# A change to a kernel

A Trainium2 kernel in raw Bass. Each change is traced through the code before it is run; then its result is given, and at the end why.

## The inputs

From the reference program:

~~~python
kernel_name = 'mk_adaln_d1_jaxref_r4_08ee38'
~~~

The reference program's inputs, by name, type and shape:

~~~text
L0_attn_x: float32 [4, 1024, 256]
L0_attn_wq: float32 [256, 256]
L0_attn_bq: float32 [256]
L0_attn_wk: float32 [256, 256]
L0_attn_bk: float32 [256]
L0_attn_wv: float32 [256, 256]
L0_attn_bv: float32 [256]
L0_attn_wg: float32 [256, 256]
L0_attn_bg: float32 [256]
L0_attn_wo: float32 [256, 256]
L0_attn_bo: float32 [256]
L0_attn_wd: float32 [16, 256]
L0_attn_bd: float32 [16]
L0_attn_gamma: float32 [256]
L0_attn_beta: float32 [256]
L0_ffn_norm_weight: float32 [256]
L0_ffn_router_w: float32 [8, 256]
L0_ffn_sw1: float32 [256, 1024]
L0_ffn_sb1: float32 [1024]
L0_ffn_sw2: float32 [1024, 256]
L0_ffn_sb2: float32 [256]
L0_ffn_ew1: float32 [8, 256, 1024]
L0_ffn_eb1: float32 [8, 1024]
L0_ffn_ew2: float32 [8, 1024, 256]
L0_ffn_eb2: float32 [8, 256]
L0_c: float32 [4, 256]
L0_wmod: float32 [256, 1536]
~~~

## The kernel

This version passes the check below. Parts that the changes do not touch are left out, as marked.

~~~python
from contextlib import ExitStack
import numpy as np
import concourse.bass as bass
from concourse import mybir
F32 = mybir.dt.float32
BF16 = mybir.dt.bfloat16
I32 = mybir.dt.int32
U32 = mybir.dt.uint32
ALU = mybir.AluOpType
ACT = mybir.ActivationFunctionType
AX = mybir.AxisListType
P = 128
B, T, E = 4, 1024, 256
H = 16
HD = E // H
NT = B * T // P
TB = T // P
KC = E // P
NE = 8
HID = 1024
HC = HID // P
GH = 4
HG = H // GH
NG = B * HG
QH = T // 512
LN2 = float(np.log(2.0))
# ... lines 27 to 31 left out
N_EXT = 9
ROWS_FAR = ROWS_NEAR + N_EXT
STEPS = 2 * QH * TB
BLOCKS = STEPS // 2
NMAX = GH * TB * 2
# ... lines 37 to 39 left out
OPEN = 1
SLOTS = 2 * B * T + NE * P
NTILE = SLOTS // P
def constants():
    f = np.float32
    k = np.arange(T)
    inv = (1.0 / 10000.0 ** (np.arange(0, HD, 2, dtype=f) / f(HD))).astype(f)
    ang = np.arange(T, dtype=f)[:, None] * inv[None, :]
    ang = np.concatenate([ang, ang], axis=-1).astype(f)
    d = np.arange(P) % HD
    cos = np.cos(ang)[:, d].T.astype(f)
    sin = (np.sin(ang)[:, d] * np.where(d % 2 == 0, -1.0, 1.0)[None, :]).T.astype(f)
    ident = np.eye(P, dtype=f)
    relu = np.maximum(np.arange(P)[:, None] - np.arange(P)[None, :], 0).astype(f)
    before = (np.arange(P)[:, None] < np.arange(P)[None, :]).astype(f)
    same_head = (np.arange(P)[:, None] // HD == np.arange(P)[None, :] // HD).astype(f) / f(HD)
# ... lines 56 to 62 stand in the diff
    place = np.broadcast_to((np.arange(2 * NT) + 1).astype(f), (P, 2 * NT)).copy()
# ... lines 64 to 70 stand in the diff
    def __init__(self, eng, sem, alone=None):
        self.eng, self.sem, self.n, self.base, self.alone = eng, sem, 0, 0, alone
    def start(self, base):
        self.base, self.n = base, 0
# ... lines 75 to 78 left out
    def apart(self, ins):
        self.n += 1
        ins.then_inc(self.sem, 1)
        self.eng.wait_ge(self.sem, self.alone(self.eng, self.base + self.n))
def build(nc, a, out, dbg=None, upto=99):
    ctx = ExitStack()
    with ctx:
        def sb(name, shape, dt=F32):
            return ctx.enter_context(nc.sbuf_tensor(name, shape, dt))
        def sem(name):
            return ctx.enter_context(nc.semaphore(name))
# ... lines 90 to 100 stand in the diff
        yS = dram("yS", [2 * B * T + SLOTS, E])
        bank = [ctx.enter_context(nc.psum_tensor(f"bank{i}", [P, 512], F32)) for i in range(4, 8)]
        score_ps = [ctx.enter_context(nc.psum_tensor(f"score{i}", [P, 2, 512], F32)) for i in range(2)]
        low = [score_ps[0][:, 0, :], score_ps[0][:, 1, :], score_ps[1][:, 0, :], score_ps[1][:, 1, :]]
        hib = [t[:, :] for t in bank]
        max_ps = hib[0:2]
        out_ps = hib[2:4]
# ... lines 108 to 116 left out
        smallT = sb("smallT", [P, 56 + NE * HC])
# ... lines 118 to 125 left out
        LDb = sb("LDb", [P, B * H])
        def region(e, k, n, dt=F32):
            ap = W[:, :, :, :].rearrange("p e w x -> p (e w x)")[:, e * 4096 + k:e * 4096 + k + n]
            return ap if dt == F32 else ap.bitcast(dt)
        stackQ = [region(4 + i, 0, 2048, BF16).rearrange("p (h t) -> p h t", h=GH) for i in range(4)]
        stackK = [region(4 + i, 2048, 2048, BF16).rearrange("p (h t) -> p h t", h=GH) for i in range(4)]
# ... lines 132 to 145 left out
        csT = sb("csT", [P, 2, T])
# ... lines 147 to 152 left out
        NTr = region(6, 0, 2048).rearrange("p (c t) -> p c t", c=KC)
        sw1 = region(6, 2048, 2048).rearrange("p (c h) -> p c h", c=KC)
        HT = region(7, 0, 4096).rearrange("p (c t) -> p c t", c=HC)
        GT2 = OT
# ... lines 157 to 163 stand in the diff
        st3 = sb("st3", [P, 4, 6])
        mvf = sb("mvf", [P, KC, 2])
        gst = sb("gst", [P, KC, 2])
        q3 = sb("q3", [P, 8, KC])
        stx = sb("stx", [P, TB, 6])
        mvx = sb("mvx", [P, TB, 2])
        q8 = sb("q8", [P, 8, TB])
        LG = sb("LG", [P, NT, NE])
# ... lines 172 to 191 stand in the diff
        Dec = [region(2, 2048 + 512 * i, 512).rearrange("p (h t) -> p h t", h=GH) for i in range(2)]
        Os = [region(3, 512 * i, 512) for i in range(2)]
        mp = sb("mp", [P, NMAX])
        mc = sb("mc", [P, NMAX // 2])
# ... lines 196 to 210 left out
        eidx = region(5, 0, 256).rearrange("p (t e) -> p t e", e=NE)
        before = region(5, 256, P)
        tile_no = region(5, 384, NTILE)
        lane = region(5, 1680, P)
        place = region(5, 1808, 2 * NT).rearrange("p (k t) -> p k t", k=2)
        part = region(5, 1872, 1)
        spare = region(4, 3640, NTILE)
        TC = 8
        one_a = [region(5, 2048 + 512 * i, 512, BF16).rearrange("p (j x) -> p j x", j=TC) for i in range(4)]
        one_b = [x.bitcast(BF16).rearrange("p (j v x) -> p j v x", j=TC, v=2) for x in
                 (region(5, 512, 576), region(5, 1088, 576), misc[:, :, :].rearrange("p k e -> p (k e)")[:, 0:576],
# ... lines 222 to 237 left out
        Xg = [misc[:, i, :] for i in range(2)]
        XT = [misc[:, 2 + i, :].rearrange("p (c t) -> p c t", c=KC) for i in range(2)]
# ... lines 240 to 242 left out
        s_cst = sem("constants_loaded")
# ... lines 244 to 247 left out
        s_wtr = sem("weights_transposed")
        s_wev = sem("weights_copied")
# ... lines 250 to 253 left out
        s_dve = sem("dve_chain")
# ... lines 255 to 259 left out
        s_proj = sem("projection_made")
        s_qkev = sem("qk_copied")
        s_vev = sem("v_copied")
# ... lines 263 to 274 left out
        s_zb = sem("decay_z")
        s_e16 = sem("decay_exp")
        s_pd = sem("decay_pd")
        s_ld = sem("log_decay")
        s_qe = sem("decay_rows")
        s_qeo = sem("decay_rows_stored")
        s_ldo = sem("log_decay_stored")
        s_ldb = sem("log_decay_loaded")
        s_kx = sem("key_rows_loaded")
        s_stk = [sem(f"stack_loaded{i}") for i in range(4)]
# ... lines 285 to 350 left out
        s_out = sem("x_stored")
        s_c5 = sem("dve_chain5")
        s_c4 = sem("rows_chain")
# ... lines 354 to 360 stand in the diff
                if eng not in count_reg:
                    count_reg[eng] = eng.alloc_register(f"count{len(count_reg)}")
                eng.reg_add(count_reg[eng], count, 0)
                count = count_reg[eng]
            eng.wait_ge(s_ones, 1)
            return count
# ... lines 367 to 369 left out
        def _(sp):
            for opened in (s_ldo, s_pout, s_gout, s_vout, s_qeo, s_od[0], s_od[1], s_mrow):
                sp.nop().then_inc(opened, OPEN)
            def first(dst, src):
                sp.dma_start(dst, src).then_inc(s_w, 16)
            def cst(dst, src):
                sp.dma_start(dst, src, allow_slow_non_contiguous=True).then_inc(s_cst, 16)
# ... lines 377 to 380 left out
            first(wdn[0:H, :], a["L0_attn_wd"])
            first(rwn[0:NE, :], a["L0_ffn_router_w"])
            first(ebn[0:NE * HC, :], a["L0_ffn_eb1"].rearrange("e (c p) -> (e c) p", p=P))
            for i, w in enumerate(("wq", "wk", "wv", "wg", "wo")):
# ... lines 385 to 388 left out
            for i, w in enumerate(("bq", "bk", "bg", "gamma", "beta")):
                col = (0, 2, 4, 8, 10)[i]
                cst(fcol[:, col:col + KC], a["L0_attn_" + w].rearrange("(c p) -> p c", p=P))
            cst(cosT, a["c_cos"])
# ... lines 393 to 398 stand in the diff
            cst(head_avg[:, :], a["c_head"])
            cst(sb1c[:, :], a["L0_ffn_sb1"].rearrange("(c p) -> p c", p=P))
            load_x(2)
            load_x(3)
            with sp.Fori(0, B) as b:
                for c in range(4):
                    w, oc = c // 2, c % 2
                    sp.wait_ge(s_p3, OPEN + 4 * b + c + 1)
                    sp.dma_start(qkS[bass.ds(b, 1), w, :, P * oc:P * oc + P, :].rearrange("o k p t -> p (o k) t"),
                                 pb[:, c, :, :]).then_inc(s_pout, 16)
                sp.wait_ge(s_gate, OPEN + 4 * b + 4)
                for oc in range(KC):
                    sp.dma_start(gS[bass.ds(b, 1), P * oc:P * oc + P, :].rearrange("o p t -> p (o t)"),
                                 gz[:, 2 * oc:2 * oc + 2, :].rearrange("p n t -> p (n t)")).then_inc(s_gout, 16)
                sp.wait_ge(s_vev, OPEN + 4 * b + 4)
# ... lines 414 to 426 stand in the diff
            sp.wait_ge(s_qeo, OPEN + 48 * B)
            for i in range(4):
                for h in range(GH):
                    sp.dma_start(stackK[i][ROW_M:ROWS_FAR, h, :], a["c_kext"].bitcast(BF16)).then_inc(s_kx, 16)
            def load_stack(b, hg):
                for j in range(6):
                    for w, part, st in ((0, Q_PART[j], stackQ[hg]), (1, K_PART[j], stackK[hg])):
# ... lines 434 to 440 stand in the diff
                sp.wait_ge(s_mx, MSEQ * (g + 1) + 2)
                st = stackQ[place_max.hg]
                sp.dma_start(st[ROW_M:ROW_M + 1, :, :].rearrange("o h (q t) -> o (h q) t", t=P), mrow[:, :]).then_inc(s_mrow, 16)
            def store_out(b, hg, qh):
                g = base_of(b) + hg
                sp.wait_ge(s_oev, 2 * g + qh + 3)
                for i in range(GH):
                    f0 = (GH * hg + i) * HD
                    sp.dma_start(sS[bass.ds(b, 1), GH * hg + i, 512 * qh:512 * qh + 512],
                                 Os[qh][32 * i + HD:32 * i + HD + 1, :]).then_inc(s_od[qh], 16)
                    sp.dma_start(oS[bass.ds(b, 1), f0:f0 + HD, 512 * qh:512 * qh + 512].rearrange("o p t -> p (o t)"),
# ... lines 452 to 480 left out
            def load3(b):
                sp.dma_start(OT, oS[bass.ds(b, 1), :, :].rearrange("o (c p) t -> p (o c) t", p=P)).then_inc(s_ot, 16)
                for h in range(H):
                    sp.dma_start(RB[HD * (h % 8):HD * (h % 8) + HD, h // 8, :],
                                 rS[bass.ds(b, 1), h, :].broadcast_to([HD, T])).then_inc(s_rb, 16)
                sp.dma_start(GT, gS[bass.ds(b, 1), :, :].rearrange("o (c p) t -> p (o c) t", p=P)).then_inc(s_ot, 16)
            def guarded(b, last):
                for hg in range(HG):
# ... lines 489 to 494 left out
                    if last and hg == 3:
# ... lines 496 to 500 left out
                        sp.dma_start(sb2_row, a["L0_ffn_sb2"].unsqueeze(0).broadcast_to([P, E])).then_inc(s_sw, 16)
                        sp.dma_start(nw_row, a["L0_ffn_norm_weight"].unsqueeze(0).broadcast_to([P, E])).then_inc(s_sw, 16)
# ... lines 503 to 506 left out
            def body3(b, last):
# ... lines 508 to 511 left out
                sp.dma_start(nS[bass.ds(b * T, T), :].rearrange("(t p) e -> p t e", p=P), H2).then_inc(s_nst, 16)
# ... lines 513 to 525 left out
            sp.dma_start(region(5, 0, 256), a["c_eidx"]).then_inc(s_rc, 16)
            sp.dma_start(before, a["c_before"]).then_inc(s_rc, 16)
            sp.dma_start(tile_no, a["c_tile"]).then_inc(s_rc, 16)
            sp.dma_start(lane, a["c_lane"]).then_inc(s_rc, 16)
            sp.dma_start(place.rearrange("p k t -> p (k t)"), a["c_place"]).then_inc(s_rc, 16)
            sp.dma_start(part, a["c_part"]).then_inc(s_rc, 16)
            sp.dma_start(spare, a["c_spare"]).then_inc(s_rc, 16)
# ... lines 533 to 536 left out
            sp.dma_start(eb2r.rearrange("p e o -> p (e o)"),
                         a["L0_ffn_eb2"].rearrange("e o -> (e o)").unsqueeze(0).broadcast_to([P, NE * E])).then_inc(s_eb2, 16)
# ... lines 539 to 547 left out
            def load_results(b):
                for k in range(2):
                    sp.dma_start(Yb[b % 2][k], yS[(k * B + b) * T:(k * B + b) * T + T, :].rearrange("(t p) e -> p t e", p=P)).then_inc(s_yl[b % 2], 16)
# ... lines 551 to 559 left out
        def _(pool):
            g = nc.gpsimd
            for opened in (s_cosm, s_dec, s_qe):
                pool.nop().then_inc(opened, OPEN)
# ... lines 564 to 570 stand in the diff
                    pool.wait_ge(s_qkev, 8 * b + 2 * c + 2)
                    if c:
                        pool.wait_ge(s_rr, OPEN + 4 * b + c)
                    g.tensor_tensor(rope_1[:, c % 2, :], qs[:, c, :], cosT, ALU.mult).then_inc(s_cosm, 1)
                    if c:
                        pool.wait_ge(s_p1, 4 * b + c)
                        g.tensor_tensor(rope_r[:, (c - 1) % 2, :], rope_r[:, (c - 1) % 2, :], pb[:, c - 1, 0, :], ALU.subtract).then_inc(s_r1, 1)
                pool.wait_ge(s_p1, 4 * b + 4)
                g.tensor_tensor(rope_r[:, 1, :], rope_r[:, 1, :], pb[:, 3, 0, :], ALU.subtract).then_inc(s_r1, 1)
                pool.wait_ge(s_ld, b + 1)
                pool.wait_ge(s_qeo, apart(pool, OPEN + 48 * b))
                chain.apart(g.tensor_scalar(qc, qrow, lt[:, 9:10], None, ALU.mult))
                chain(g.tensor_copy(qeb[:, 3, :], qc))
# ... lines 584 to 591 stand in the diff
                done = 0
                for s in range(STEPS):
                    qh, kt, hp = s // 16, s % 16 // 2, s % 2
                    if kt // 4 == qh:
                        if s == 0:
                            pool.wait_ge(s_dect, GH * (gr + 1))
# ... lines 598 to 604 left out
            def pool3(b):
                chain.start(POOL3 + 2 * b)
                bb = bass.ds(b, 1)
                if not isinstance(b, int):
                    pool.wait_ge(s_g2e, apart(pool, OPEN + 4 * b - 4))
                chain.apart(g.tensor_tensor(gabo, rows[:, 0, bb, :].rearrange("p o e -> p (o e)"), bo_row[:, :], ALU.mult))
                xb = X[:, bass.ds(b * TB, TB), :]
                g.tensor_tensor(xb, xb, gabo.unsqueeze(1).broadcast_to([P, TB, E]), ALU.add).then_inc(s_xbo, 1)
                pool.wait_ge(s_h2, b + 1)
                chain.apart(g.tensor_tensor(gbsb, rows[:, 3, bb, :].rearrange("p o e -> p (o e)"), sb2_row, ALU.mult))
                g.tensor_tensor(xb, xb, gbsb.unsqueeze(1).broadcast_to([P, TB, E]), ALU.add).then_inc(s_xsb, 1)
            POOL3 = B * POOL_CH
# ... lines 617 to 621 left out
            def stage_indices(dst, src, tile, count):
                g.tensor_copy(dst[:, :], src[:, bass.ds(tile, 4)]).then_inc(s_gi, 1)
                pool.wait_ge(s_gi, apart(pool, count) if not isinstance(count, int) else count)
# ... lines 625 to 642 left out
            def pool5(it, last):
# ... lines 644 to 649 left out
                for u in range(4):
                    if not last:
                        if u >= 2:
                            pool.wait_ge(s_xtr, apart(pool, OPEN + 4 * it + 3 + u))
                        gather(u)
                    pool.wait_ge(s_y, apart(pool, 4 * it + u + 1))
# ... lines 656 to 662 left out
        def _(act):
# ... lines 664 to 666 left out
            act.wait_ge(s_wev, 6)
            s.activation(cE, smallT[:, 48:56].rearrange("p (c b) -> p c b", c=KC), ACT.Exp, scale=-1.0).then_inc(s_ce, 1)
            for n in range(8):
                b, half = n // 2, n % 2
                act.wait_ge(s_mod, n + 2)
                s.copy(rows[:, 2 * half:2 * half + 2, b, :], low[n % 4].rearrange("p (k e) -> p k e", k=2)).then_inc(s_rowc, 1)
            act.wait_ge(s_cst, 16 * N_CST)
            with act.Fori(0, B) as b:
                for half in range(2):
                    for fc in range(KC):
                        n = 2 * half + fc
                        act.wait_ge(s_tr, apart(act, OPEN + 4 * b + n + 1))
                        if n == 0:
                            act.wait_ge(s_proj, OPEN + 17 * b)
                            act.wait_ge(s_mean, apart(act, OPEN + b))
                            act.wait_ge(s_modc, 1)
                        s.activation(hT[:, fc, 512 * half:512 * half + 512], low[n][:, :], ACT.Identity,
                                     bias=modT[:, fc, bass.ds(b, 1)], scale=modT[:, 2 + fc, bass.ds(b, 1)],
                                     accum_out=hsum[:, 2 * fc + half:2 * fc + half + 1]).then_inc(s_hT, 1)
                def part1(c):
# ... lines 687 to 689 left out
                    s.copy(pb[:, c, 0, :], rope_r[:, c % 2, :]).then_inc(s_p1, 1)
                def part2(c):
                    act.wait_ge(s_r1, 4 * b + c + 1)
                    s.copy(pb[:, c, 1, :], rope_r[:, c % 2, :]).then_inc(s_p2, 1)
# ... lines 694 to 700 stand in the diff
                    s.activation(qs[:, c, 512 * half:512 * half + 512], hib[j % 4], ACT.Identity,
# ... lines 702 to 712 stand in the diff
                    s.activation(gz[:, j - 8, :], hib[j % 4], ACT.Silu, bias=fcol[:, 4 + oc:5 + oc]).then_inc(s_gate, 1)
                part2(1)
                part1(2)
# ... lines 716 to 725 stand in the diff
            act.wait_ge(s_vout, OPEN + 16 * B)
            act.wait_ge(s_proj, OPEN + 17 * B)
            def out_copy(gr, qh):
                act.wait_ge(s_pv, BLOCKS * gr + 8 * qh + 8 + 4)
                act.wait_ge(s_od[qh], OPEN + 128 * gr)
                s.copy(Os[qh], out_ps[qh]).then_inc(s_oev, 1)
            def act_slot(b, hg):
                gr = base_of(b) + hg
                for i in range(GH):
                    hcol = b * H + (GH * hg + i)
                    s.activation(Dec[hg % 2][:, i, :], relu_t[:, :], ACT.Exp, scale=LDb[:, bass.ds(hcol, 1)]).then_inc(s_dect, 1)
                for st in range(STEPS):
                    act.wait_ge(s_s, STEPS * gr + st + 1)
                    act.wait_ge(s_pv, BLOCKS * gr + st // 2 + 1)
                    s.activation(Pb[st % PRING], score_ps[st % 2][:, :, :], ACT.Exp).then_inc(s_exp, 1)
# ... lines 741 to 745 left out
            with act.Fori(0, B) as b:
                for hg in range(HG):
                    if hg < 2:
                        act.wait_ge(s_dec, apart(act, OPEN + 16 * base_of(b)))
                    else:
                        act.wait_ge(s_dec, apart(act, OPEN + 16 * (base_of(b) + hg - 1)))
                    act_slot(b, hg)
            def act_shared(b):
                for half in range(2):
                    for hc in range(HC):
# ... lines 756 to 759 left out
                        s.activation(HT[:, hc, :], hib[n % 2], ACT.Relu, bias=sb1c[:, hc:hc + 1]).then_inc(s_relu, 1)
            def act3b(b):
                for n in range(4):
                    act.wait_ge(s_ntr, 4 * b + n + 1)
                    half, fc = n // 2, n % 2
                    s.copy(NTr[:, fc, 512 * half:512 * half + 512], low[n]).then_inc(s_nT, 1)
# ... lines 766 to 771 left out
            s.activation(PR.rearrange("p t e -> p (t e)"), LG[:, :, :].rearrange("p t e -> p (t e)"), ACT.Exp, scale=-1.0).then_inc(s_ex4, 1)
            act_shared(B - 1)
            def x_copy(i, it, u):
# ... lines 775 to 777 left out
                s.copy(XT[u % 2].rearrange("p c t -> p (c t)"), hib[2 + u % 2][:, 0:KC * P]).then_inc(s_xT, 1)
            def relu(i, u, e):
                act.wait_ge(s_htr, apart(act, i + 1))
                if not (isinstance(i, int) and i < 2):
                    act.wait_ge(s_d, apart(act, i - 1))
                for hc in range(HC):
                    s.activation(Ht[u % 2][:, hc, :], low[2 + hc // 4][:, P * (hc % 4):P * (hc % 4) + P], ACT.Relu,
                                 bias=smallT[:, bass.ds(e * HC + 56 + hc, 1)]).then_inc(s_hr, 1)
            def act5(it, first, last):
                for u in range(4):
                    i = 4 * it + u
                    e = act.value_load(ET[0:1, bass.ds(i, 1)], min_val=0, max_val=NE - 1)
# ... lines 790 to 799 left out
            with act.Fori(0, B // 2) as ib:
                for j in range(2):
                    act.wait_ge(s_yl[j], apart(act, 32 * ib + 32))
                    for t in range(TB):
                        ins = s.activation(Yb[j][0][:, t, :], Yb[j][0][:, t, :], ACT.Identity, scale=WG[:, 0, bass.ds(2 * TB * ib + TB * j + t, 1)])
                    ins.then_inc(s_w0, 1)
        @block.vector
        def _(dve):
            v = nc.vector
            for opened in (s_p3, s_vev, s_rr, s_g2e, s_mean, s_zb, s_g2m, s_mc):
                dve.nop().then_inc(opened, OPEN)
            chain = Chain(dve, s_dve)
            for i in range(5):
                dve.wait_ge(s_wtr, i + 1)
# ... lines 814 to 819 stand in the diff
            chain(v.tensor_tensor(scT, smallT[:, 48:56].rearrange("p (c b) -> p c b", c=KC), cE, ALU.mult))
            dve.wait_ge(s_ones, 1)
            for c in range(KC):
# ... lines 823 to 832 left out
            def statistics(b):
# ... lines 834 to 837 left out
                chain(ins)
                for t in range(TB * b, TB * b + TB):
                    ins = v.bn_aggr(mv1[:, t, :], st6[:, t, :])
                chain(ins)
                chain(v.tensor_scalar(tmpA[:, tiles], mv1[:, tiles, 1], 1e-5, None, ALU.add))
                rsqrt(chain, rst1[:, tiles], tmpB[:, tiles], tmpA[:, tiles])
            statistics(0)
            dve.wait_ge(s_mod, 1)
            v.tensor_copy(modT[:, 0:2, :], hib[2][:, 0:8].rearrange("p (n b) -> p n b", n=2)).then_inc(s_dve, 1)
            chain.n += 1
            v.tensor_scalar(modT[:, 2:4, :], hib[2][:, 8:16].rearrange("p (n b) -> p n b", n=2), 1.0, None, ALU.add).then_inc(s_modc, 1)
            statistics(1)
            dve.wait_ge(s_cst, 16 * N_CST)
            chain(v.tensor_scalar(fcol[:, 0:2], fcol[:, 0:2], 0.25, None, ALU.mult))
            chain(v.memset(Vx[:, :, :, HD:32], 1.0))
            base1 = chain.n
            def normalise(b):
                for t in range(TB):
# ... lines 856 to 858 left out
                    v.tensor_scalar(xh[:, t, :], X[:, bass.ds(tt, 1), :].rearrange("p o e -> p (o e)"),
                                    mv1[:, bass.ds(tt, 1), 0], rst1[:, bass.ds(tt, 1)],
                                    ALU.subtract, ALU.mult).then_inc(s_xh, 1)
            def batch(b, base, last):
                chain.start(base)
                dve.wait_ge(s_hT, OPEN + 4 * b + 4)
                chain(v.tensor_tensor(mean2[:, :], hsum[:, 0:4:2], hsum[:, 1:4:2], ALU.add))
                v.tensor_scalar(mean2[:, :], mean2[:, :], 1.0 / T, None, ALU.mult).then_inc(s_mean, 1)
# ... lines 867 to 872 stand in the diff
                    chain(v.tensor_tensor(rope_s[:, c % 2, :], rope_s[:, c % 2, :], sinT, ALU.mult))
                    dve.wait_ge(s_cosm, OPEN + 4 * b + c + 1)
                    if c >= 2:
                        rest2(c - 2)
                        dve.wait_ge(s_p3, OPEN + 4 * b + c - 1)
                    else:
                        dve.wait_ge(s_p3, OPEN + 4 * b)
# ... lines 880 to 912 stand in the diff
            normalise(0)
            base1 = chain.n
            batch(0, base1, False)
            assert chain.n == per1
            statistics(2)
            statistics(3)
            base2 = chain.base + chain.n - per1
# ... lines 920 to 948 left out
            def invert(b0, b1, count):
                dve.wait_ge(s_sums, count)
                v.reciprocal(sums[:, b0:b1, :], sums[:, b0:b1, :]).then_inc(s_inv, 1)
            ch3 = Chain(dve, s_c3, apart)
            def front_a(b):
# ... lines 954 to 959 left out
                ch3.apart(ins)
# ... lines 961 to 966 left out
            def front_b(b):
# ... lines 968 to 970 left out
                v.tensor_copy(gst[:, :, :].rearrange("p c k -> p (c k)"), hib[0][:, 0:4]).then_inc(s_gst, 1)
                dve.wait_ge(s_gst, b + 1)
                ch3(v.tensor_tensor(q3[:, 0, :], gst[:, :, 0], gst[:, :, 0], ALU.mult))
                ch3(v.tensor_tensor(q3[:, 1, :], gst[:, :, 1], q3[:, 0, :], ALU.subtract))
# ... lines 975 to 978 left out
                ch3(v.tensor_tensor(q3[:, 4, :], fcol[:, 10:12], q3[:, 4, :], ALU.subtract))
# ... lines 980 to 985 left out
            def tail(b):
# ... lines 987 to 989 left out
                for n in range(4):
                    dve.wait_ge(s_wo, 4 * b + n + 1)
                    u = U[:, n % 2, :].rearrange("p (t e) -> p t e", t=2)
                    v.tensor_tensor(u, low[n][:, :].rearrange("p (t e) -> p t e", t=2),
                                    rows[:, 0, bass.ds(b, 1), :].broadcast_to([P, 2, E]), ALU.mult).then_inc(s_woev, 1)
                    dve.wait_ge(s_woev, 4 * b + n + 1)
                    xx = X[:, bass.ds(b * TB + 2 * n, 2), :]
# ... lines 997 to 999 left out
                ch3.apart(ins)
                for t in range(TB):
                    ins = v.bn_stats(stx[:, t, :], X[:, bass.ds(b * TB + t, 1), :].rearrange("p o e -> p (o e)"))
                ch3.apart(ins)
# ... lines 1004 to 1010 left out
                cb, sbr = (rows[:, k, bass.ds(b, 1), :].rearrange("p o e -> p (o e)") for k in (2, 1))
                for t in range(TB):
                    ins = v.scalar_tensor_tensor(H2[:, t, :], X[:, bass.ds(b * TB + t, 1), :].rearrange("p o e -> p (o e)"),
                                                 mvx[:, t, 0:1], cb, ALU.subtract, ALU.mult)
# ... lines 1015 to 1018 left out
                ch3.apart(ins)
                for t in range(TB):
                    ins = v.bn_stats(stx[:, t, :], H2[:, t, :])
                ch3.apart(ins)
# ... lines 1023 to 1034 left out
            def dve_shared(b, n0, n1):
                dve.wait_ge(s_xsb, b + 1)
                for n in range(n0, n1):
                    dve.wait_ge(s_g2, OPEN + 4 * b + n + 1)
                    u = U[:, n % 2, :].rearrange("p (t e) -> p t e", t=2)
                    v.tensor_tensor(u, hib[2 + n % 2].rearrange("p (t e) -> p t e", t=2),
                                    rows[:, 3, bass.ds(b, 1), :].broadcast_to([P, 2, E]), ALU.mult).then_inc(s_g2m, 1)
# ... lines 1042 to 1044 left out
            def dve3b(b):
                dve.wait_ge(s_lg, b + 1)
                v.tensor_copy(LG[:, bass.ds(b * TB, TB), :].rearrange("p t e -> p (t e)"), hib[3][:, 0:TB * NE]).then_inc(s_lgc, 1)
# ... lines 1048 to 1098 left out
            c5(v.reciprocal(sm, sm))
# ... lines 1100 to 1103 left out
            c5(v.tensor_copy(TOT.rearrange(flat), low[1][:, 0:NT * NE]))
# ... lines 1105 to 1107 left out
            c5(v.tensor_tensor(EXC, CUM.rearrange("p e t -> p t e"), TOT, ALU.subtract))
# ... lines 1109 to 1111 left out
            c5(v.tensor_tensor(tslot, tinc, ntf, ALU.subtract))
            c5(v.tensor_scalar(tslot, tslot, float(P), None, ALU.mult))
            c5(v.tensor_tensor(EXC, EXC, tslot.unsqueeze(1).broadcast_to([P, NT, NE]), ALU.add))
            c5(v.tensor_tensor(POS.rearrange(flat), low[0][:, 0:NT * NE], EXC.rearrange(flat), ALU.add))
# ... lines 1116 to 1127 left out
            def slot_marks(c):
# ... lines 1129 to 1132 left out
                c5(v.tensor_tensor(one_a[c % 4], lane.unsqueeze(1).broadcast_to([P, TC, P]),
                                   RF[:, k, t0:t0 + TC].unsqueeze(2).broadcast_to([P, TC, P]), ALU.is_equal))
                c5(v.tensor_tensor(ob[:, :, 1, :], tile_no.unsqueeze(1).broadcast_to([P, TC, NTILE]),
                                   QF[:, k, t0:t0 + TC].unsqueeze(2).broadcast_to([P, TC, NTILE]), ALU.is_equal))
                c5(v.tensor_scalar(ob[:, :, 0, :], ob[:, :, 1, :], part[:, 0:1], None, ALU.mult))
                v.tensor_tensor(ob[:, :, 1, :], ob[:, :, 1, :], place[:, k, t0:t0 + TC].unsqueeze(2).broadcast_to([P, TC, NTILE]), ALU.mult).then_inc(s_ob, 1)
# ... lines 1139 to 1147 left out
            c5(v.tensor_copy(sums4, low[2][:, 0:2 * NTILE]))
            c5(v.scalar_tensor_tensor(dest, sums4[:, NTILE:2 * NTILE], float(P), sums4[:, 0:NTILE], ALU.mult, ALU.add))
            c5(v.scalar_tensor_tensor(unused, sums4[:, NTILE:2 * NTILE], 0.5, spare, ALU.is_lt, ALU.mult))
# ... lines 1151 to 1153 left out
            c5(v.tensor_scalar(unused, token, float(B * T), float(-B * T), ALU.is_ge, ALU.mult))
# ... lines 1155 to 1157 left out
            def hidden(i, u):
                for half in range(2):
# ... lines 1160 to 1162 left out
                    v.tensor_copy(Hn[u % 2][:, 512 * half:512 * half + 512], low[half]).then_inc(s_hn, 1)
            def result(i, it, u, e):
# ... lines 1165 to 1169 left out
                v.tensor_tensor(Yt[u % 2], hib[u % 2][:, 0:E], eb2r[:, bass.ds(e, 1), :].rearrange("p o e -> p (o e)"), ALU.add).then_inc(s_y, 1)
            def dve5(it, last):
                for u in range(4):
                    i = 4 * it + u
                    e = dve.value_load(ET[0:1, bass.ds(i, 1)], min_val=0, max_val=NE - 1)
# ... lines 1175 to 1184 left out
            with dve.Fori(0, B // 2) as ib:
                for j in range(2):
                    y0, y1 = Yb[j]
                    dve.wait_ge(s_w0, 2 * ib + j + 1)
                    for t in range(TB):
                        ins = v.scalar_tensor_tensor(y1[:, t, :], y1[:, t, :], WG[:, 1, bass.ds(2 * TB * ib + TB * j + t, 1)], y0[:, t, :], ALU.mult, ALU.add)
                    ins.then_inc(s_c6, 1)
                    dve.wait_ge(s_c6, 4 * ib + 2 * j + 1)
                    v.tensor_tensor(y1, y1, rows[:, 3, bass.ds(2 * ib + j, 1), :].broadcast_to([P, TB, E]), ALU.mult).then_inc(s_c6, 1)
                    dve.wait_ge(s_c6, 4 * ib + 2 * j + 2)
                    xx = X[:, bass.ds(2 * TB * ib + TB * j, TB), :]
                    v.tensor_tensor(xx, xx, y1, ALU.add).then_inc(s_fin, 1)
        @block.tensor
        def _(pe):
            t = nc.tensor
            for opened in (s_g2, s_xtr, s_tr, s_proj):
                pe.nop().then_inc(opened, OPEN)
            pe.wait_ge(s_w, 16 * N_W)
            banks = low + hib
# ... lines 1204 to 1208 left out
            for src, n, col in ((wdn, H, 0), (rwn, NE, 32), (cn, B, 48)):
                for c in range(KC):
                    ins = t.transpose(hib[1][:, col + n * c:col + n * c + n], src[0:n, P * c:P * c + P], ident[0:n, 0:n])
            ins = t.transpose(hib[1][:, 56:56 + NE * HC], ebn[0:NE * HC, :], ident[0:NE * HC, 0:NE * HC])
            ins.then_inc(s_wtr, 1)
            pe.wait_ge(s_sc, 8)
            pe.wait_ge(s_wev, 6)
            pe.wait_ge(s_wm, 16)
            for n in range(4):
                for c in range(KC):
                    ins = t.matmul(hib[2][:, 4 * n:4 * n + 4], wmod[:, c, P * n:P * n + P], scT[:, c, :], start=c == 0, stop=c == KC - 1)
            ins.then_inc(s_mod, 1)
            for n in range(8):
                b, half = n // 2, n % 2
                if n >= 4:
                    pe.wait_ge(s_rowc, n - 3)
                for c in range(KC):
                    ins = t.matmul(low[n % 4], scB[:, c, b, :], wmod[:, c, 512 + 512 * half:1024 + 512 * half], start=c == 0, stop=c == KC - 1)
# ... lines 1227 to 1232 stand in the diff
                    w, oc, half = (0, 1, 3)[j // 4], j % 4 // 2, j % 2
                    for c in range(KC):
                        ins = t.matmul(dst, wT[:, w, c, P * oc:P * oc + P], hT[:, c, 512 * half:512 * half + 512], start=c == 0, stop=c == KC - 1)
                elif j < 16:
                    for k in range(2):
                        tt = 2 * (j - 12) + k
                        for c in range(KC):
# ... lines 1240 to 1246 stand in the diff
                    for fc in range(KC):
                        n = 2 * half + fc
                        for k in range(4):
                            tt = 4 * half + k
# ... lines 1251 to 1269 stand in the diff
            pe.wait_ge(s_vev, OPEN + 4 * B)
            pe.wait_ge(s_zb, OPEN + B)
            pe.wait_ge(s_kx, 16 * 16)
            pe.nop().then_inc(s_pv, 4)
            def max_scores(gr, hg, x, uses):
                h, qt, kh = x // 16, x % 16 // 2, x % 2
                if x == 0:
                    pe.wait_ge(s_stk[hg], 16 * 13 * uses)
# ... lines 1278 to 1297 left out
            def weigh(gr, hg, blk):
# ... lines 1299 to 1305 left out
                for i in range(GH):
# ... lines 1307 to 1310 left out
            def head_stats(b):
                pe.wait_ge(s_fst, b + 1)
                t.matmul(hib[0][:, 0:4], head_avg[:, :], mvf[:, :, :].rearrange("p c k -> p (c k)"), start=True, stop=True).then_inc(s_gmm, 1)
            def pe_slot(b, hg, last):
# ... lines 1315 to 1321 left out
                def max_here(place):
                    while nxt and done[0] < max_items(place):
# ... lines 1324 to 1348 left out
            def pe3(b):
                pe.wait_ge(s_gt, b + 1)
                for n in range(4):
                    if n == 0:
                        pe.wait_ge(s_nT, 4 * b)
                    for k in range(2):
                        tt = 2 * n + k
                        for c in range(KC):
                            ins = t.matmul(low[n][:, E * k:E * k + E], OT[:, c, P * tt:P * tt + P], wT[:, 4, c, :], start=c == 0, stop=c == KC - 1)
                    ins.then_inc(s_wo, 1)
            def pe_shared(b, between=lambda place: None):
                pe.wait_ge(s_sw, 64)
                pe.wait_ge(s_gst, b + 2 if not isinstance(b, int) else B)
                for half in range(2):
                    for hc in range(HC):
# ... lines 1364 to 1368 left out
                        for c in range(KC):
                            ins = t.matmul(hib[n % 2], sw1[:, c, P * hc:P * hc + P], NTr[:, c, 512 * half:512 * half + 512], start=c == 0, stop=c == KC - 1)
# ... lines 1371 to 1373 left out
                    for m in range(2):
# ... lines 1375 to 1380 left out
                        for k in range(2):
                            for hc in range(HC):
                                ins = t.matmul(hib[2 + n % 2][:, E * k:E * k + E], HT[:, hc, P * (2 * m + k):P * (2 * m + k) + P], sw2[:, hc, :],
# ... lines 1384 to 1386 left out
            def pe3b(b):
                pe.wait_ge(s_n, b + 1)
                pe.wait_ge(s_woev, 4 * b + 4)
                for n in range(4):
                    half, fc = n // 2, n % 2
                    for k in range(4):
                        ins = t.transpose(low[n][:, P * k:P * k + P], H2[:, 4 * half + k, P * fc:P * fc + P], ident[:, :])
# ... lines 1394 to 1414 left out
            def counts():
# ... lines 1416 to 1419 left out
                t.matmul(low[1][:, 0:NT * NE], ones[:, :], mm, start=True, stop=True).then_inc(s_pe4, 1)
# ... lines 1421 to 1510 left out
~~~

## The check

Each version is built for the chip and then run in the instruction-level simulator with its race detector on. The run must end, and the outputs must be finite and agree with the reference within bounds. A version can fail by a data race, a semaphore race, a deadlock, NaN or inf, wrong values, a read of memory that it has not written, or a refusal by the build. The simulator fills memory that was never written with NaN and refuses most reads of bytes that still belong to an earlier tile.

## Change 1, to the kernel above

~~~diff
--- before.py
+++ after.py
@@ -56,7 +56,7 @@
     hi, lo = (k // 8 * 8).astype(f), (k % 8).astype(f)
     one = np.ones(T, f)
     kext = (np.stack([one] + [hi] * 3 + [lo] * 3 + [one] * 3).view(np.uint32) >> 16).astype(np.uint16)
-    qrow = np.broadcast_to(k.astype(f), (H, T)).copy()
+    qrow = (np.arange(P)[:, None] % TB * P + np.arange(P)[None, :]).astype(f)
     eidx = np.broadcast_to(np.tile(np.arange(NE) - NE, NT).astype(f), (P, NT * NE)).copy()
     tile = np.broadcast_to(np.arange(NTILE).astype(f), (P, NTILE)).copy()
     lane = np.broadcast_to(np.arange(P).astype(f), (P, P)).copy()
@@ -64,7 +64,9 @@
     part = np.arange(P).astype(f)[:, None].copy()
     spare = (np.arange(NTILE)[None, :] * P + np.arange(P)[:, None] + P + 2 * B * T).astype(f)
     return {"c_cos": cos, "c_sin": np.ascontiguousarray(sin), "c_ident": ident, "c_relu": relu, "c_before": before,
-            "c_head": same_head, "c_kext": kext, "c_qrow": qrow, "c_lane": lane, "c_place": place, "c_part": part, "c_spare": spare, "c_eidx": eidx, "c_tile": tile}
+            "c_head": same_head, "c_kext": kext, "c_qrow": qrow, "c_eight": (np.arange(P)[None, :] // TB == np.arange(H)[:, None]).astype(f), "c_lane": lane, "c_place": place, "c_part": part, "c_spare": spare, "c_eidx": eidx, "c_tile": tile}
+ORDER = [0, 1, 2, 3, 16] + list(range(4, 16))
+PROJECTED = {j: n + 1 for n, j in enumerate(ORDER)}
 def max_items(place):
     return min(NMAX, -(-NMAX * (place + 1) // PLACES))
 class Chain:
@@ -90,11 +92,11 @@
         def dram(name, shape, dt=F32):
             return nc.dram_tensor(name, shape, dt).ap() if not dbg else nc.dram_tensor(name, shape, dt, kind="ExternalOutput").ap()
         qkS = dram("qkS", [B, 2, 3, E, T], BF16)
-        qeS = dram("qeS", [B, H, N_EXT, T], BF16)
+        qeS = dram("qeS", [B, N_EXT, H, T], BF16)
         vS = dram("vS", [B, P, TB, H * 32])
         gS = dram("gS", [B, E, T])
         oS = dram("oS", [B, E, T])
-        ldS = dram("ldS", [B, H])
+        ldS = dram("ldS", [B, H, TB])
         sS = dram("sS", [B, H, T])
         rS = dram("rS", [B, H, T])
         nS = dram("nS", [B * T, E])
@@ -157,7 +159,9 @@
         U = wT[:, 0:2, :, :].rearrange("p w c e -> p w (c e)")
         sums = wT[:, 2, :, :].rearrange("p c e -> p (c e)").rearrange("p (b x) -> p b x", b=B)
         misc = sb("misc", [P, 4, E])
-        qrow = misc[0:H, :, :].rearrange("p k e -> p (k e)")
+        qrow = misc[:, 0, 0:P]
+        eight = misc[0:H, 0, P:2 * P]
+        wdr = misc[:, 1, :].rearrange("p (c h q) -> p c h q", c=KC, h=H)
         mag, sgn = wT[:, 3, 0, :], wT[:, 3, 1, :]
         gabo, gbsb, sb2_row, nw_row = (misc[:, i, :] for i in range(4))
         sb1c = sb("sb1c", [P, HC])
@@ -172,20 +176,20 @@
         xh = region(2, 0, 2048).rearrange("p (t e) -> p t e", t=TB)
         hT = region(2, 2048, 2048).rearrange("p (c t) -> p c t", c=KC)
         qs = region(3, 0, 4096).rearrange("p (c t) -> p c t", c=4)
-        gz = region(4, 0, 2048).rearrange("p (n t) -> p n t", n=4)
+        gz = region(1, 0, 2048).rearrange("p (n t) -> p n t", n=4)
         Vx = region(5, 0, 4096).rearrange("p (t h c) -> p t h c", t=TB, h=H)
         pb = region(6, 0, 4096 + 2048, BF16).rearrange("p (c k t) -> p c k t", c=4, k=3)
         qe = W[:, 7, 1, :].bitcast(BF16)
         rope_s = region(0, 0, 2048).rearrange("p (k t) -> p k t", k=2)
         rope_1 = region(0, 2048, 2048).rearrange("p (k t) -> p k t", k=2)
         rope_r = region(7, 2048, 2048).rearrange("p (k t) -> p k t", k=2)
-        qeb = region(1, 0, 3072, BF16)[0:H].rearrange("p (r t) -> p r t", r=6)
-        qc = region(1, 3072, 1024)[0:H]
+        qeb = region(1, 3200, 384, BF16).rearrange("p (r x) -> p r x", r=6)
+        qc = region(1, 3072, P)
         hsum = sb("hsum", [P, 4])
         mean2 = sb("mean2", [P, 2])
         bd16 = sb("bd16", [H, 1])
-        lt = sb("lt", [H, 16])
-        l3 = sb("l3", [H, 3], BF16)
+        lt = sb("lt", [P, 16])
+        l3 = sb("l3", [P, 3], BF16)
         Pb = [region(0, 1024 * i, 1024).rearrange("p (h t) -> p h t", h=2) for i in range(4)] + \
              [region(1, 1024 * i, 1024).rearrange("p (h t) -> p h t", h=2) for i in range(4)]
         Vst = [region(2, 1024 * i, 1024).rearrange("p (t c) -> p t c", t=TB) for i in range(2)]
@@ -354,7 +358,7 @@
         s_rows = sem("rows_ready")
         s_c6 = sem("dve_chain6")
         block = ctx.enter_context(nc.Block())
-        N_W, N_CST = 10, 14
+        N_W, N_CST = 10, 15
         count_reg = {}
         def apart(eng, count):
             if not isinstance(count, int):
@@ -393,6 +397,7 @@
             cst(sinT, a["c_sin"])
             cst(bv_row[:, :], a["L0_attn_bv"].unsqueeze(0).broadcast_to([P, E]))
             cst(bd16[:, :], a["L0_attn_bd"].unsqueeze(1))
+            cst(eight, a["c_eight"])
             cst(qrow, a["c_qrow"])
             cst(bo_row[:, :], a["L0_attn_bo"].unsqueeze(0).broadcast_to([P, E]))
             cst(relu_t[:, :], a["c_relu"])
@@ -414,13 +419,13 @@
                 sp.dma_start(vS[bass.ds(b, 1), :, :, :].rearrange("o p t c -> p (o t) c"),
                              Vx.rearrange("p t h c -> p t (h c)")).then_inc(s_vout, 16)
                 sp.wait_ge(s_ld, b + 1)
-                sp.dma_start(ldS[bass.ds(b, 1), :].rearrange("o h -> h o"), lt[:, 8:9]).then_inc(s_ldo, 16)
+                sp.dma_start(ldS[bass.ds(b, 1), :, :].rearrange("o h q -> (h q) o"), lt[:, 8:9]).then_inc(s_ldo, 16)
                 sp.wait_ge(s_qe, OPEN + b + 1)
                 for r0, r1, src in ((0, 3, 0), (3, 6, 0), (6, 9, 3)):
-                    sp.dma_start(qeS[bass.ds(b, 1), :, r0:r1, :].rearrange("o h r t -> h (o r) t"),
+                    sp.dma_start(qeS[bass.ds(b, 1), r0:r1, :, :].rearrange("o r h (q x) -> (h q) (o r) x", x=P),
                                  qeb[:, src:src + 3, :]).then_inc(s_qeo, 16)
             sp.wait_ge(s_ldo, OPEN + 16 * B)
-            sp.dma_start(LDb[:, :], ldS.rearrange("b h -> (b h)").unsqueeze(0).broadcast_to([P, B * H])).then_inc(s_ldb, 16)
+            sp.dma_start(LDb[:, :], ldS.rearrange("b h q -> (b h) q")[:, 0:1].rearrange("x o -> o x").broadcast_to([P, B * H]), allow_slow_non_contiguous=True).then_inc(s_ldb, 16)
             sp.wait_ge(s_pout, OPEN + 64 * B)
             sp.wait_ge(s_gout, OPEN + 32 * B)
             sp.wait_ge(s_vout, OPEN + 16 * B)
@@ -434,7 +439,7 @@
                         src = qkS[bass.ds(b, 1), w, part, 64 * hg:64 * hg + 64, :].rearrange("o (h d) t -> d (o h) t", d=HD)
                         sp.dma_start(st[16 * j:16 * j + 16, :, :], src).then_inc(s_stk[hg], 16)
                 sp.dma_start(stackQ[hg][ROWS_NEAR:ROWS_FAR, :, :],
-                             qeS[bass.ds(b, 1), GH * hg:GH * hg + GH, :, :].rearrange("o h r t -> r (o h) t")).then_inc(s_stk[hg], 16)
+                             qeS[bass.ds(b, 1), :, GH * hg:GH * hg + GH, :].rearrange("o r h t -> r (o h) t")).then_inc(s_stk[hg], 16)
             def load_v(b, hg):
                 sp.dma_start(Vst[hg % 2], vS[bass.ds(b, 1), :, :, P * hg:P * hg + P].rearrange("o p t c -> p (o t) c")).then_inc(s_vld[hg % 2], 16)
             def place_max(g):
@@ -564,7 +569,7 @@
             chain = Chain(pool, s_pool, apart)
             g.memset(ones[:, :], 1.0).then_inc(s_ones, 1)
             pool.wait_ge(s_cst, 16 * N_CST)
-            POOL_CH = 8
+            POOL_CH = 6
             with pool.Fori(0, B) as b:
                 chain.start(b * POOL_CH)
                 for c in range(4):
@@ -584,8 +589,7 @@
                 chain.apart(g.tensor_tensor(qc, qc, qeb[:, 3, :], ALU.subtract))
                 chain(g.tensor_copy(qeb[:, 4, :], qc))
                 chain.apart(g.tensor_tensor(qeb[:, 5, :], qc, qeb[:, 4, :], ALU.subtract))
-                for i in range(3):
-                    chain.apart(g.tensor_copy(qeb[:, i, :], l3[:, i:i + 1].to_broadcast([H, T])))
+                chain(g.tensor_copy(qeb[:, 0:3, :], l3[:, :].unsqueeze(2).broadcast_to([P, 3, P])))
                 g.nop().then_inc(s_qe, 1)
             def pool_slot(b, hg):
                 gr = base_of(b) + hg
@@ -694,7 +698,7 @@
                 for j in range(8):
                     c, half = j // 2, j % 2
                     w, oc = c // 2, c % 2
-                    act.wait_ge(s_proj, OPEN + 17 * b + j + 1)
+                    act.wait_ge(s_proj, OPEN + 17 * b + PROJECTED[j])
                     if j == 0:
                         act.wait_ge(s_rr, OPEN + 4 * b)
                         act.wait_ge(s_cosm, OPEN + 4 * b)
@@ -702,11 +706,15 @@
                                  bias=fcol[:, 2 * w + oc:2 * w + oc + 1], scale=0.25 if w == 0 else 1.0).then_inc(s_qkev, 1)
                     if j == 5:
                         part1(0)
+                        act.wait_ge(s_zb, OPEN + b + 1)
+                        s.activation(lt[:, 1:2], lt[:, 0:1], ACT.Exp, scale=-1.0).then_inc(s_e16, 1)
                     if j == 7:
                         part2(0)
                         part1(1)
+                        act.wait_ge(s_pd, b + 1)
+                        s.activation(lt[:, 3:4], lt[:, 2:3], ACT.Exp, scale=-8.0 * LN2).then_inc(s_e16, 1)
                 for j in range(8, 12):
-                    act.wait_ge(s_proj, OPEN + 17 * b + j + 1)
+                    act.wait_ge(s_proj, OPEN + 17 * b + PROJECTED[j])
                     if j == 8:
                         act.wait_ge(s_gout, OPEN + 32 * b)
                     oc = (j - 8) // 2
@@ -716,10 +724,6 @@
                 part2(2)
                 part1(3)
                 part2(3)
-                act.wait_ge(s_zb, OPEN + b + 1)
-                s.activation(lt[:, 1:2], lt[:, 0:1], ACT.Exp, scale=-1.0).then_inc(s_e16, 1)
-                act.wait_ge(s_pd, b + 1)
-                s.activation(lt[:, 3:4], lt[:, 2:3], ACT.Exp, scale=-8.0 * LN2).then_inc(s_e16, 1)
             act.wait_ge(s_ldb, 16)
             act.wait_ge(s_pout, OPEN + 64 * B)
             act.wait_ge(s_qeo, OPEN + 48 * B)
@@ -814,6 +818,8 @@
                 v.tensor_copy(wT[:, i, :, :].rearrange("p c e -> p (c e)"), (low + hib)[i]).then_inc(s_wev, 1)
             dve.wait_ge(s_wtr, 6)
             v.tensor_copy(smallT[:, :], hib[1][:, 0:56 + NE * HC]).then_inc(s_wev, 1)
+            dve.wait_ge(s_wev, 6)
+            chain(v.tensor_copy(wdr, smallT[:, 0:KC * H].rearrange("p (c h) -> p c h", c=KC).unsqueeze(3).broadcast_to([P, KC, H, TB])))
             dve.wait_ge(s_ce, 1)
             chain(v.tensor_scalar(cE, cE, 1.0, None, ALU.add))
             chain(v.reciprocal(cE, cE))
@@ -867,6 +873,19 @@
                 def rest2(c):
                     dve.wait_ge(s_p2, 4 * b + c + 1)
                     v.tensor_tensor(pb[:, c, 2, :], rope_r[:, c % 2, :], pb[:, c, 1, :], ALU.subtract).then_inc(s_p3, 1)
+                def log_decay(b):
+                    dve.wait_ge(s_e16, 2 * b + 2)
+                    chain(v.tensor_scalar(lt[:, 5:6], lt[:, 3:4], -2.0 ** -5, 1.0, ALU.mult, ALU.add))
+                    chain(v.tensor_scalar(lt[:, 6:7], lt[:, 5:6], -1.0, 1.0, ALU.mult, ALU.add))
+                    chain(v.tensor_scalar(lt[:, 7:8], lt[:, 6:7], 1.0 / 7, 1.0 / 6, ALU.mult, ALU.add))
+                    for k in (5, 4, 3, 2, 1):
+                        chain(v.tensor_scalar(lt[:, 7:8], lt[:, 7:8], lt[:, 6:7], 1.0 / k, ALU.mult, ALU.add))
+                    chain(v.tensor_tensor(lt[:, 9:10], lt[:, 7:8], lt[:, 6:7], ALU.mult))
+                    chain(v.tensor_scalar(lt[:, 8:9], lt[:, 9:10], -1.0, None, ALU.mult))
+                    chain(v.tensor_copy(l3[:, 0:1], lt[:, 8:9]))
+                    chain(v.tensor_tensor(lt[:, 10:11], lt[:, 8:9], l3[:, 0:1], ALU.subtract))
+                    chain(v.tensor_copy(l3[:, 1:2], lt[:, 10:11]))
+                    v.tensor_tensor(l3[:, 2:3], lt[:, 10:11], l3[:, 1:2], ALU.subtract).then_inc(s_ld, 1)
                 for c in range(4):
                     dve.wait_ge(s_qkev, apart(dve, 8 * b + 2 * c + 2))
                     chain(v.stream_shuffle(rope_s[:, c % 2, :], qs[:, c, :], [i ^ 1 for i in range(32)]))
@@ -880,33 +899,25 @@
                     v.tensor_tensor(rope_r[:, c % 2, :], rope_1[:, c % 2, :], rope_s[:, c % 2, :], ALU.add).then_inc(s_rr, 1)
                     if c == 1 and not last:
                         normalise(b + 1)
+                    if c == 0:
+                        dve.wait_ge(s_proj, OPEN + 17 * b + PROJECTED[16])
+                        dve.wait_ge(s_ldo, OPEN + 16 * b)
+                        dve.wait_ge(s_qe, OPEN + b)
+                        v.tensor_copy(lt[:, 0:1], low[0][:, 0:1]).then_inc(s_zb, 1)
+                    if c == 1:
+                        dve.wait_ge(s_e16, 2 * b + 1)
+                        chain(v.tensor_scalar(lt[:, 4:5], lt[:, 1:2], 1.0, None, ALU.add))
+                        v.reciprocal(lt[:, 2:3], lt[:, 4:5]).then_inc(s_pd, 1)
+                    if c == 2:
+                        log_decay(b)
                 for n in range(4):
-                    dve.wait_ge(s_proj, OPEN + 17 * b + 12 + n + 1)
+                    dve.wait_ge(s_proj, OPEN + 17 * b + PROJECTED[12 + n])
                     if n == 0:
                         dve.wait_ge(s_vout, OPEN + 16 * b)
                     for k in range(2):
                         ins = v.tensor_tensor(Vx[:, 2 * n + k, :, 0:HD], hib[n][:, E * k:E * k + E].rearrange("p (h d) -> p h d", h=H),
                                               bv_row[:, :].rearrange("p (h d) -> p h d", h=H), ALU.add)
                     ins.then_inc(s_vev, 1)
-                dve.wait_ge(s_proj, OPEN + 17 * b + 17)
-                dve.wait_ge(s_ldo, OPEN + 16 * b)
-                dve.wait_ge(s_qe, OPEN + b)
-                v.tensor_tensor(lt[:, 0:1], hib[0][0:H, 0:1], bd16[:, :], ALU.add).then_inc(s_zb, 1)
-                dve.wait_ge(s_e16, 2 * b + 1)
-                chain(v.tensor_scalar(lt[:, 4:5], lt[:, 1:2], 1.0, None, ALU.add))
-                v.reciprocal(lt[:, 2:3], lt[:, 4:5]).then_inc(s_pd, 1)
-                dve.wait_ge(s_e16, 2 * b + 2)
-                chain(v.tensor_scalar(lt[:, 5:6], lt[:, 3:4], -2.0 ** -5, 1.0, ALU.mult, ALU.add))
-                chain(v.tensor_scalar(lt[:, 6:7], lt[:, 5:6], -1.0, 1.0, ALU.mult, ALU.add))
-                chain(v.tensor_scalar(lt[:, 7:8], lt[:, 6:7], 1.0 / 7, 1.0 / 6, ALU.mult, ALU.add))
-                for k in (5, 4, 3, 2, 1):
-                    chain(v.tensor_scalar(lt[:, 7:8], lt[:, 7:8], lt[:, 6:7], 1.0 / k, ALU.mult, ALU.add))
-                chain(v.tensor_tensor(lt[:, 9:10], lt[:, 7:8], lt[:, 6:7], ALU.mult))
-                chain(v.tensor_scalar(lt[:, 8:9], lt[:, 9:10], -1.0, None, ALU.mult))
-                chain(v.tensor_copy(l3[:, 0:1], lt[:, 8:9]))
-                chain(v.tensor_tensor(lt[:, 10:11], lt[:, 8:9], l3[:, 0:1], ALU.subtract))
-                chain(v.tensor_copy(l3[:, 1:2], lt[:, 10:11]))
-                v.tensor_tensor(l3[:, 2:3], lt[:, 10:11], l3[:, 1:2], ALU.subtract).then_inc(s_ld, 1)
                 rest2(2)
                 rest2(3)
             per1 = 1 + 8 + 1 + 3 + 5 + 2 + 3
@@ -1227,6 +1238,7 @@
                 ins.then_inc(s_mod, 1)
             pe.wait_ge(s_rowc, 8)
             pe.wait_ge(s_modc, 1)
+            pe.wait_ge(s_cst, 16 * N_CST)
             def project(b, j):
                 dst = hib[j % 4]
                 if j < 12:
@@ -1240,7 +1252,8 @@
                             ins = t.matmul(dst[:, E * k:E * k + E], hT[:, c, P * tt:P * tt + P], wT[:, 2, c, :], start=c == 0, stop=c == KC - 1)
                 else:
                     for c in range(KC):
-                        ins = t.matmul(dst[0:H, 0:1], smallT[:, H * c:H * c + H], mean2[:, c:c + 1], start=c == 0, stop=c == KC - 1)
+                        ins = t.matmul(low[0][:, 0:1], wdr[:, c, :, :].rearrange("p h q -> p (h q)"), mean2[:, c:c + 1], start=c == 0, stop=False)
+                    ins = t.matmul(low[0][:, 0:1], eight, bd16[:, :], start=False, stop=True)
                 ins.then_inc(s_proj, 1)
             with pe.Fori(0, B) as b:
                 for half in range(2):
@@ -1251,19 +1264,18 @@
                             pe.wait_ge(s_xh, TB * b + tt + 1)
                             if n == 0 and k == 0:
                                 pe.wait_ge(s_hT, OPEN + 4 * b)
+                                pe.wait_ge(s_zb, OPEN + b)
                             ins = t.transpose(low[n][:, P * k:P * k + P], xh[:, tt, P * fc:P * fc + P], ident[:, :])
                         ins.then_inc(s_tr, 1)
-                for j in range(17):
+                for j in ORDER:
                     if j == 0:
                         pe.wait_ge(s_hT, OPEN + 4 * b + 4)
                         pe.wait_ge(s_vev, OPEN + 4 * b)
-                        pe.wait_ge(s_zb, OPEN + b)
                     elif 4 <= j < 12:
                         pe.wait_ge(s_qkev, 8 * b + j - 3)
                     elif 12 <= j < 16:
                         pe.wait_ge(s_gate, OPEN + 4 * b + j - 11)
                     elif j == 16:
-                        pe.wait_ge(s_vev, OPEN + 4 * b + 1)
                         pe.wait_ge(s_mean, OPEN + b + 1)
                     project(b, j)
             pe.wait_ge(s_hT, OPEN + 4 * B)
~~~

### Trace

**Step 1, the hunks in order.**
- `constants`: `c_qrow` becomes [128,128], and `c_eight` [16,128] is new. `ORDER` and `PROJECTED` are new.
- DRAM: `qeS` is [B,9,H,T] and `ldS` is [B,H,8].
- `misc`: `qrow`, `eight` and `wdr` are views of planes 0 and 1.
- `gz` moves to region 1, words 0–2047. `qc` is at 3072–3199 and `qeb` at 3200–3583. `lt` and `l3` grow to 128 partitions.
- `N_CST` is 15, with one more `cst`.
- SP: the `ldS`, `qeS` and `LDb` patterns change.
- Pool: `POOL_CH` is 6, and one copy replaces three.
- ACT: waits go through `PROJECTED`, and the two decay exponentials move forward.
- DVE: `wdr` is built, and the decay chain moves inside the `c` loop.
- PE: a wait on `s_cst`; item 16 goes to `low[0]` with a bias matmul; the order of projections and the place of the `s_zb` wait change.

**Step 2, arithmetic of the new layout.** Partition m means h = m//8, q = m%8, since 16·8 = 128. `wdr` holds `smallT[:, 16c+h]` repeated 8 times: 2·16·8 = 256 words, exactly plane 1. `eight[h,m]` is 1 where m//8 == h, so the third matmul, K=16, M=128, N=1, adds `bd16[h]`. Its operands both start at partition 0, with 16 partitions each. Flags run start, neither, stop, so the group accumulates in one bank. `qrow[m,x] = 128·(m%8)+x` is the position t of slice q. `qeb` has 384 fp32 words = 768 bf16 = 6·128, which matches `(r x)`. The values are the old ones, reshaped.

**Step 3, DRAM patterns.** The store `"o r h (q x) -> (h q) (o r) x"` has h step 1024 and q step 128, so `(h q)` merges; the shape is [128,3,128] on both sides. The load `"o r h t -> r (o h) t"` yields [9,4,1024] for `stackQ[ROWS_NEAR:ROWS_FAR]`, row order unchanged. `ldS` takes `[128,1]` from `lt[:, 8:9]`; `LDb` reads q = 0 of each of 64 (b,h) pairs, and `act_slot` indexes `b * H + h`. The element-wise broadcast makes 128·64 = 8192 short runs, well below 65,535 per engine. Three stores still give 48 on `s_qeo`.

**Step 4, who writes the new operands before PE reads them?** `eight` and `bd16` come by `cst`; one call was added and 14 became 15, and PE now has `pe.wait_ge(s_cst, 16 * N_CST)`. `wdr` is written by DVE after `dve.wait_ge(s_wev, 6)`, five copies plus the one of `smallT`, and the DVE chain waits for it long before `s_mean`. Item 16 waits `s_mean, OPEN + b + 1`, so both `wdr` and `mean2` are ordered. The DMA into plane 0 and the DVE write into plane 1 are disjoint bytes.

**Step 5, counts.** `PROJECTED`: 0→1, 3→4, 16→5, 4→6, 11→13, 12→14, 15→17. ACT at j=4 waits 6, DVE for V waits 14 to 17, DVE for item 16 waits 5; 17 per batch still holds. DVE chain in one batch: 1 for the mean, 8 for rope, 1 at c=1, then 3+5+2+3, total 23 = `per1`. The extra `wdr` link lies before `base1 = chain.n`. Pool: `apart`, `chain`, `apart`, `chain`, `apart`, `chain` is 6. The body of `Chain.__call__` is left out; DVE uses it between dependent operations, which shows that it waits only if that body does so.

**Step 6, PSUM banks.** Can item 16 in `low[0]` meet ACT reading it? PE passes `s_hT, OPEN + 4 * b + 4` at j=0, after all four ACT reads. The next batch's transposes into `low[0]` pass `s_zb, OPEN + b`, which DVE raises on the copy itself. For b=0 that is the opening value, and `s_rowc, 8` covers earlier readers. `hib[0]` at j=0 needs only `s_vev` now, since nothing else reads it after V. j=4 waits `s_qkev` 8b+1, the reader of j=0. After the loop PE waits `s_zb, OPEN + B`. Every bank reuse is covered.

**Step 7, deadlock: batch 0.** DVE sets `s_mean`; PE does 0–3, then 16. DVE c=0 needs qkev 2 and cosm 1, raises rr, then waits proj 5 and copies zb. ACT does j=4,5, then `part1(0)` on rr, then zb, giving e16 = 1. DVE c=1 needs qkev 4 and cosm 2; Pool gives cosm 2 after rr 1. DVE then normalises batch 1, sees e16 = 1 and raises pd. Pool subtracts after p1 1, so r1 = 1; ACT at j=7 runs `part2(0)`, `part1(1)` on rr 2, then pd, so e16 = 2. DVE c=2 needs qkev 6, cosm 3 (rr 2 and r1 1 precede it) and p2 1, all available, then `log_decay` on e16 2. c=3 needs p2 2 from `part2(1)` after the gates; PE gives those on qkev alone. V then needs gate counts. The run ends.

Does a middle batch, b=2, add a cycle? DVE c=0 waits `s_ldo` 33 and `s_qe` 3, which SP and Pool produce from batch 1 only; neither waits on batch 2. For b=3 `last` only drops the normalise. There is no cycle. (`part1`'s own waits are left out in part.)

**Step 8, WAR on `lt` and `l3`.** `log_decay(b)` rewrites `lt[:, 8:9]`, read by SP's DMA: the `s_ldo, OPEN + 16 * b` wait at c=0 precedes it. Pool's reads of `lt[:, 9:10]` and `l3` end before `s_qe`, whose `nop` follows the chain wait of step 5. ACT's read of `lt[:, 0:1]` is behind e16, which DVE awaited in the previous batch. `qeb` is rewritten only after `s_qeo, OPEN + 48 * b`.

**Step 9, `gz` in region 1.** Region 1 becomes `Pb[4..7]` in attention, and ACT waits for `s_pout`, `s_qeo`, `s_vout` there, not for `s_gout`. Is the last gate store unordered against the exponential? SP waits `s_gout, OPEN + 32 * B` before it loads the stacks; PE waits `s_stk`; ACT waits `s_s` before writing `Pb`. The chain orders them. In the projection phase `gz` 0–2047, `qc` and `qeb` are disjoint, and reuse waits `s_gout, OPEN + 32 * b`. Setup uses of region 1 are in lines left out; the first `gz` write follows PE's whole setup.

**Step 10, `misc` later.** `gabo` and `gbsb` overwrite planes 0 and 1. Pool has waited `s_ld` of the last batch, which lies behind zb and so behind PE's last read of `eight` and `wdr`. `qrow` is read by Pool alone, and Pool waits for that read in `chain.apart`. No conflict.

**Step 11, legality.** Pool touches only SBUF; DVE's PSUM read is fp32; `l3[:, :].unsqueeze(2).broadcast_to([P, 3, P])` is a 3-D step-0 read, and `wdr`'s source is p, c, h, q with q step 0. Pool's `b*6` wait values differ from `8*b`; whether register supply suffers cannot be formed from the print.

**Step 12, weighing.** No fault survives. The riskiest new access is `gz` under `Pb`, closed by `sp.wait_ge(s_gout, OPEN + 32 * B)` ahead of the stack loads. What remains is in left-out lines: early users of region 1 and registers. The forecast is a pass.

Verdict before the run: it passes the check (chance of passing: 84 in 100).

### Result

The version passed the check.

## Why change 1 passed

A near version failed with a data race:

~~~text
RaceCondition: Single-core race (core 0)
READ(smallT) without proper synchronization with prior op WRITE(smallT) which is DVE instruction #6, but this READ is only synchronized with DVE instructions through #0.
Prior Instruction I-4190 : DVE TensorCopy wait:S[weights_transposed]>=6 out=[dt.float32@smallT_set:[[120, 128], [1, 120]]] in=[dt.float32@bank5_set:[[512, 128], [1, 120]]]  update:S[weights_copied]++1
Current Instruction I-4191 : DVE TensorCopy out=[dt.float32@misc_set+256:[[1024, 128], [1, 256]]] in=[dt.float32@smallT_set:[[120, 128], [1, 32], [0, 8]]]  update:S[dve_chain]++1
~~~

From that version to this one:

~~~diff
--- before.py
+++ after.py
@@ -819,4 +819,5 @@
             dve.wait_ge(s_wtr, 6)
             v.tensor_copy(smallT[:, :], hib[1][:, 0:56 + NE * HC]).then_inc(s_wev, 1)
+            dve.wait_ge(s_wev, 6)
             chain(v.tensor_copy(wdr, smallT[:, 0:KC * H].rearrange("p (c h) -> p c h", c=KC).unsqueeze(3).broadcast_to([P, KC, H, TB])))
             dve.wait_ge(s_ce, 1)
~~~

The exposed place is the added `wdr` copy. It sits directly behind `v.tensor_copy(smallT[:, :], ...)`, on the same engine, and reads columns 0 to 31 of what that instruction writes (columns 0 to 119).

In the kernel before the change, the next DVE read of `smallT` was the `scT` multiply. That one comes after `dve.wait_ge(s_ce, 1)`, and ACT raises `s_ce` only after its own `act.wait_ge(s_wev, 6)`, so the write was already complete. The `wdr` copy stands before the `s_ce` wait and gets nothing from it.

`dve.wait_ge(s_wev, 6)` supplies the order: five weight copies and the `smallT` copy raise `s_wev` to 6. Without that line the near version's run names exactly this pair, I-4190 writing `smallT` and I-4191 reading it, synchronized only through DVE #0. The sole difference between the two versions is that wait.

The rule is in the Trainium skill's VectorE page: the DRAIN between DVE instructions does not make a same-engine read-after-write safe, and a semaphore does. Message and page agree.

Downstream, PE's `s_cst` wait covers `eight` and `bd16`, and `s_mean` puts `wdr` and `mean2` before item 16.

The trace in hindsight. The forecast was right. Step 4 decided it: it quotes `dve.wait_ge(s_wev, 6)`, counts "five copies plus the one of `smallT`", and so closes the pair that the near run names. It did not say that the `s_ce` wait had protected earlier reads. Recounted: 23 chain links, 6 Pool links, 17 projections per batch, 8192 runs, `s_ldo` 33 and `s_qe` 3 at b=2. Step 5 rests on the left-out body of `Chain.__call__`, step 7 partly on `part1`'s left-out waits, step 9 on left-out setup uses of region 1. The pass settles for the check, build and simulator, the doubts about those and about register supply in step 11; it settles nothing about a run on a chip.

To carry over. When a new VectorE instruction is inserted right behind the one that writes its input, check that a semaphore wait that covers that write, or an explicit drain, stands between them; a later wait that protected the older readers does not cover the earlier position.
